# A change to a kernel

A Trainium2 kernel in raw Bass. Each change is traced through the code before it is run; then its result is given, and at the end why.

## The inputs

From the reference program:

~~~python
kernel_name = 'mk_flamingo_gated_d2_seqx_r8_9332f6'
~~~

The reference program's inputs, by name, type and shape:

~~~text
x: float32 [16, 128, 128]
ctx_512: float32 [16, 77, 64]
g_xattn: float32 [2]
g_ffn: float32 [2]
L0_xattn_Wq: float32 [128, 128]
L0_xattn_Wkv: float32 [256, 64]
L0_xattn_Wo: float32 [128, 128]
L0_ffn_gate_w: float32 [128, 8]
L0_ffn_w1: float32 [8, 128, 512]
L0_ffn_w2: float32 [8, 512, 128]
L1_xattn_Wq: float32 [128, 128]
L1_xattn_bq: float32 [128]
L1_xattn_Wk: float32 [64, 128]
L1_xattn_bk: float32 [128]
L1_xattn_Wv: float32 [64, 128]
L1_xattn_bv: float32 [128]
L1_xattn_Wo: float32 [128, 128]
L1_xattn_bo: float32 [128]
L1_ffn_Wr: float32 [8, 128]
L1_ffn_br: float32 [8]
L1_ffn_W1: float32 [8, 512, 128]
L1_ffn_b1: float32 [8, 512]
L1_ffn_W2: float32 [8, 128, 512]
L1_ffn_b2: float32 [8, 128]
L1_ffn_gamma: float32 [128]
L1_ffn_beta: float32 [128]
~~~

## The kernel

This version passes the check below. Parts that the changes do not touch are left out, as marked.

~~~python
from contextlib import ExitStack
import concourse.bass as bass
from concourse import mybir
F32 = mybir.dt.float32
I32 = mybir.dt.int32
U32 = mybir.dt.uint32
BF16 = mybir.dt.bfloat16
ALU = mybir.AluOpType
ACT = mybir.ActivationFunctionType
AX = mybir.AxisListType
P = 128
B = 16
D = 128
T = 128
KL = 77
C = 64
H = 16
HD = D // H
E = 8
F = 512
FC = F // P
EPS = 1e-5
SCALE = HD ** -0.5
NTOK = B * T
# ... lines 25 to 28 left out
UN = 4
G = 4
# ... lines 31 to 39 stand in the diff
L_LOADS = ((0, 2), (2, 4), (4, 8), (8, 12), (12, 16))
L_ADDS = (2, 5, 7, 10, 13, 14, 15)
class Step:
# ... lines 43 to 46 left out
    def at(self, mult, add=0):
        v = self.c * mult + add
        return v if self.i is None else self.i * (UN * mult) + v
    def lap(self, n, mult, add=0):
        v = (self.c // n) * mult + add
        return v if self.i is None else self.i * (UN // n * mult) + v
    def slot(self, n):
        return self.c % n
class Stage:
    def __init__(self, sem, n, every=1, base=0):
        self.sem, self.n, self.every, self.base = sem, n, every, base
    def wait(self, eng, b, k=None):
        v = b.lap(self.every, self.n, self.base + (self.n if k is None else k))
# ... lines 60 to 81 left out
def build(nc, a, out):
    ctx = ExitStack()
    with ctx:
        def sb(name, shape, dt=F32):
            return ctx.enter_context(nc.sbuf_tensor(name, shape, dt))
        def sem(name):
            return ctx.enter_context(nc.semaphore(name))
        x = sb("x", [P, B * D])
        xfa = sb("xfa", [P, B, ROW])
        wa1 = sb("wa1", [P, E * F])
        wa2 = sb("wa2", [P, E * F])
# ... lines 93 to 101 stand in the diff
        def part(user, p, n, dt=F32):
            words = n if dt == F32 else n // 2
# ... lines 104 to 108 left out
        probs = [[part("attention", M, NC * T) for g in range(G)] for r in range(2)]
        q_s = [part("attention", P, T) for r in range(2)]
        mxs = part("attention", P, T, BF16)
        den = part("attention", P, T)
        ons = part("attention", P, T)
        xn = [sb(f"xn{r}", [P, D]) for r in range(2)]
        xnT = sb("xnT", [P, T])
# ... lines 116 to 119 left out
        mxp = [sb(f"mxp{r}", [P, P], BF16) for r in range(2)]
# ... lines 121 to 173 left out
        lrs = sb("lrs", [P, 4, B])
        ident = sb("ident", [P, P])
# ... lines 176 to 183 stand in the diff
        wide = sb("wide", [P, 512], BF16)
        mhalf = sb("mhalf", [P, 4])
# ... lines 186 to 198 left out
        wk = [sb(f"wk{l}", [C + 1, D]) for l in range(2)]
        wv = [sb(f"wv{l}", [C + 1, D]) for l in range(2)]
# ... lines 201 to 217 left out
        bank = [ctx.enter_context(nc.psum_tensor(f"bank{i}", [P, 512], F32)) for i in range(8)]
# ... lines 219 to 232 left out
        def hear(eng, name):
            eng.wait_ge(told[name], 1)
        def say(ins, name):
            ins.then_inc(told[name], 1)
        counts = {e: 0 for e in own}
        def linker(eng, name):
            def link(ins):
                counts[name] += 1
                ins.then_inc(own[name], 1)
                eng.wait_ge(own[name], counts[name])
# ... lines 243 to 247 left out
        both = {k: sem(f"s_{k}") for k in ONE | PAIR}
# ... lines 249 to 275 left out
            return 0 <= b.c < B
        def steps(step, more=lambda s: None):
# ... lines 278 to 290 stand in the diff
            return ap[:, :].rearrange("p (g r) -> p g r", g=G)[:, :, o:o + G]
        def live_pair(b):
# ... lines 293 to 295 left out
        LATE = [
            (wq[1][:, :], a["L1_xattn_Wq"]), (wo[1][:, :], a["L1_xattn_Wo"]),
            (wk[1][0:C, :], a["L1_xattn_Wk"]), (wk[1][C:C + 1, :], row(a["L1_xattn_bk"])),
            (wv[1][0:C, :], a["L1_xattn_Wv"]), (wv[1][C:C + 1, :], row(a["L1_xattn_bv"])),
# ... lines 300 to 303 left out
            (bet[:, :], a["L1_ffn_beta"].partition_broadcast(P)),
            (b1_in[:, :], a["L1_ffn_b1"].rearrange("e (c p) -> (e c) p", p=P)),
# ... lines 306 to 319 stand in the diff
        def _(sp):
            def load(dst, src, key):
                sp.dma_start(dst, src).then_inc(ld[key], 16)
# ... lines 323 to 333 left out
            def load_rest():
# ... lines 335 to 337 left out
                with nc.allow_non_contiguous_dma(reason="two biases of 128 numbers, reordered"):
                    for dst, src in LATE:
# ... lines 340 to 343 left out
            def attention():
                S = layers[1]
                for c in range(B):
                    s = Step(c)
                    S["cmb"].wait(sp, s.back(UN))
                    for k in range(2):
                        sp.dma_start(ob[s.slot(UN)][:, k, :], o_dram[0][k * NTOK + c * T:k * NTOK + (c + 1) * T, :])\
                            .then_inc(s_ob[s.slot(UN)], 16)
            def load_tiles(l):
# ... lines 353 to 358 left out
                def tile(t):
# ... lines 360 to 365 left out
                    sp.dma_start(xg[t.slot(UN)][:, :], xg_dram[bass.ds(r, P), :]).then_inc(s_xg[l][t.slot(UN)], 16)
# ... lines 367 to 382 left out
            for g, (lo, hi) in enumerate(L_LOADS):
                for k in range(2):
                    sp.dma_start(obx[:, k, lo:hi, :], pair_rows(k, lo, hi)).then_inc(l_row[g], 16)
# ... lines 386 to 394 left out
        def _(pool):
            link = linker(pool, "pool")
            def fill(out_, pattern, base, mult, keep=ALU.not_equal, value=1.0):
                link(pool.affine_select(out=out_, in_=out_, compare_op=keep, fill=value, base=base,
                                        pattern=pattern, channel_multiplier=mult))
            def iota(out_, pattern, base, mult):
                pool.iota(out_, pattern=pattern, base=base, channel_multiplier=mult,
# ... lines 402 to 406 left out
            fill(ident[:, :], [[-1, P]], 0, 1)
            tell(pool, "ident")
            link(pool.memset(rows[:, :, :], 1.0))
            fill(rows[:, :, :], [[-HD, G], [-32, G]], 0, 1, ALU.is_ge, 0.0)
            fill(rows[:, :, :], [[HD, G], [32, G]], HD - 1, -1, ALU.is_ge, 0.0)
            link(pool.memset(zero_row[:, :], 0.0))
            tell(pool, "rows")
# ... lines 414 to 421 stand in the diff
            pair = ident[:, :].rearrange("p (g a j) -> p g a j", g=G, a=8)
            four = of_head[:, 0:4 * G].rearrange("p (g j) -> p g j", g=G)
            two = of_head[:, 4 * G:6 * G].rearrange("p (g j) -> p g j", g=2)
            one = of_head[:, 6 * G:7 * G]
# ... lines 426 to 432 stand in the diff
            def constants():
                link(pool.memset(bo_3[:, :], 0.0))
                link(pool.memset(tri[:, :], 1.0))
                fill(tri[:, :], [[1, P]], 0, -1, ALU.is_gt, 0.0)
                link(pool.memset(onesb[:, :], 1.0))
                link(pool.memset(lt8[:, :, :], 1.0))
                fill(lt8[:, :, :], [[1, E], [-1, E]], 0, 0, ALU.is_ge, 0.0)
# ... lines 440 to 444 left out
                iota(tok[:, :], [[T, B]], 0, 1)
# ... lines 446 to 454 left out
            def attention(l):
# ... lines 456 to 463 left out
                def step(s):
                    b4, b6, b7 = (s.back(n) for n in (4, 6, 7))
                    if live_pair(b4):
# ... lines 467 to 469 left out
                        for j in range(2):
                            pool.tensor_scalar(xfa[:, b4.c - 1 + j, 0:D], x[:, seq(b4.back(1 - j))], fmv[:, j, 0:1],
                                               frs[:, j, 1:2], ALU.subtract, ALU.mult).then_inc(S["f2"].sem, 1)
                    if live(s) and s.c % 2 == 0:
# ... lines 474 to 479 left out
                        pool.tensor_tensor(q_, mv[:, :, 0], r_, ALU.mult).then_inc(rs.sem, 1)
                        rs.wait(pool, of, 3)
                        pool.tensor_scalar(nq, q_, -1.0, None, ALU.mult).then_inc(rs.sem, 1)
                    ready = b6 if b6.c == B - 1 else b7
                    if live_pair(ready) and (ready.c == B - 1) == (ready is b6):
# ... lines 485 to 489 left out
            def scatter_tiles(l):
                S = layers[l]
                def tile(t):
# ... lines 493 to 495 left out
                    pool.indirect_dma_start(
                        out=o_dram[l], in_=o_sb[t.slot(UN)][:, :], in_offset=None,
                        out_offset=bass.IndirectOffsetOnAxis(ap=ids[t.slot(UN)][:, :], axis=0),
                    ).then_inc(s_os[l][t.slot(UN)], 16)
# ... lines 500 to 531 stand in the diff
                if l == 0:
                    end_phase(pool)
                    pool.wait_ge(phase, 8)
            def finish(b):
                pool.wait_ge(l_nrm, b + 1)
                pool.tensor_tensor(nrm[:, b, :], nrm[:, b, :], gam[:, :], ALU.mult).then_inc(l_gam, 1)
# ... lines 538 to 541 left out
            for n, (lo, hi) in enumerate(L_GROUPS):
                eps_, r_ = (lrs[:, k, lo:hi] for k in range(2))
                pool.wait_ge(l_mv, hi)
                pool.tensor_scalar(eps_, lmv[:, lo:hi, 1], EPS, None, ALU.add).then_inc(l_rs, 1)
                pool.wait_ge(l_rs, 2 * n + 1)
                pool.tensor_tensor(r_, eps_, mhalf[:, 0:hi - lo], ALU.pow).then_inc(l_rs, 1)
# ... lines 548 to 552 left out
        def _(pe):
            link = linker(pe, "pe")
            def mm(out_, lhsT, rhs, start=True, stop=True):
                return pe.matmul(out_, lhsT, rhs, start=start, stop=stop)
            def tr(out_, in_, n, idn=ident):
                return pe.transpose(out_, in_, idn[0:n, 0:n])
            def unread(o, n):
                for _ in range(n):
                    mm(o, wide[:, 0:P], wide[:, 0:o.shape[1]])
# ... lines 562 to 573 stand in the diff
            def both_hear(*names):
                for n in names:
                    hear(pe, n)
            def set_up():
                hear(pe, "wide")
                unread(bank[1][:, :], 10)
                hear(pe, "ident")
                pe.wait_ge(ld["w0"], 16 * 3)
                tr(bank[0][:, 0:P], w_nat[:, 0, :], P)
                tr(bank[0][0:C, P:2 * P], wkv_nat[:, 0, :], P)
                say(tr(bank[0][0:C, 2 * P:3 * P], wkv_nat[:, 1, :], P), "wT")
                pe.wait_ge(ld["ctx"], 16)
                for b in range(B):
                    ins = tr(bank[2 + b // 6][0:C, b % 6 * KL:(b % 6 + 1) * KL], ctx_nat[:, b, :], KL)
                    if b % 6 == 5 or b == B - 1:
                        say(ins, f"ctxT{b // 6}")
                unread(bank[1][:, :], 3)
                hear(pe, "w")
                hear(pe, "ctxS0")
                keys(0, 0, bank[5], "a")
                keys(0, 0, bank[0], "d")
                for g in (1, 2):
                    hear(pe, f"ctxS{g}")
                    keys(0, g, bank[5 + g])
                say(tr(bank[3][:, 0:P], w_nat[:, 1, :], P), "woT")
            def more(l):
# ... lines 600 to 612 stand in the diff
                        pe.wait_ge(ld["w1"], 16 * len(LATE))
                        S["ex"].wait(pe, Step(B - 1))
                        tr(bank[2][:, 308:308 + E], wr_nat[:, :], E)
                        say(tr(bank[2][:, 316:316 + FC * E], b1_in[:, :], FC * E), "gate1")
                        for g in range(3):
                            keys(1, g, bank[g])
                    if s >= B + 2:
# ... lines 620 to 626 stand in the diff
                        unread(bank[2][:, :], 4)
                    if s == B + 3:
# ... lines 629 to 634 left out
                def at(s):
                    if l == 0:
                        first(s)
# ... lines 638 to 641 left out
            def turn(g):
                src = (wb1 if g < E else wb2)[:, g % E * F:(g % E + 1) * F]
                if g >= 4:
                    pe.wait_ge(w_copied, g - 3)
                for c in range(FC):
                    ins = tr(bank[g % 4][:, c * P:(c + 1) * P], src[:, c * P:(c + 1) * P], P)
                ins.then_inc(w_turned, 1)
            def attention(l):
                S = layers[l]
                def score_bank(g):
                    return bank[(4, 5, 0, 1)[g]]
                def scores_for_max(b):
# ... lines 654 to 660 stand in the diff
                        both_hear(*kept(l, b.c // 6))
# ... lines 662 to 669 stand in the diff
                    for c in range(NC):
                        for g in range(G):
                            rows32 = slice(32 * g, 32 * g + 32)
                            mm(score_bank(g)[0:M, c * T:(c + 1) * T], kz[rows32, b.c, c, :],
                               q_s[b.slot(2)][rows32, :], c == 0, False)
                def turn_max(b):
# ... lines 676 to 682 stand in the diff
                    for g in (2, 3, 0, 1):
                        rows32 = slice(32 * g, 32 * g + 32)
                        mm(score_bank(g)[0:M, 0:NC * T], less[rows32, :, :],
                           mxs[rows32, :].unsqueeze(1).to_broadcast([32, NC, T]), False, True).then_inc(S["st"].sem, 1)
                def values(b):
# ... lines 688 to 707 stand in the diff
                            ins = mm(bank[6][32 * g:32 * g + 32, T:2 * T], keep[:, c, :],
                                     probs[b.slot(2)][g][:, c * T:(c + 1) * T], c == 0, c == NC - 1)
                    ins.then_inc(S["pv"].sem, 1)
                def logits(b):
# ... lines 712 to 714 left out
                    for j in range(2):
                        ins = mm(bank[7][:, 256 + E * j:256 + E * (j + 1)], xfT[:, j * P:(j + 1) * P], gate[l][:, :])
                    ins.then_inc(S["lg"].sem, 1)
                def step(s):
# ... lines 719 to 721 left out
                    if live(b3):
                        values(b3)
# ... lines 724 to 731 stand in the diff
                        logits(b5)
                    if live_pair(b6):
                        S["f3"].wait(pe, b6, 8)
                        if l == 0 and b6.c == 1:
                            hear(pe, "consts")
                        r0, r1 = bank[7][:, 272:280], bank[7][:, 280:288]
                        mm(r0, tri[:, :], mb[:, 0, :], True, False)
                        mm(r0, onesb[:, :], cum[:, :], False, True)
                        mm(r1, tri[:, :], mb[:, 1, :], True, False)
# ... lines 741 to 747 stand in the diff
                    if live(b3):
                        S["rc"].wait(pe, b3)
                        o = bank[6][:, 2 * T:3 * T]
                        if l == 1:
                            mm(o, onesb[0:65, :], bo_3[:, :], True, False)
                        mm(o, ons[:, :], wo[l][:, :], l == 0, True).then_inc(S["wo"].sem, 1)
                    if live(b2):
                        less_max(b2)
                    if live(s):
                        S["xn"].wait(pe, s)
                        tr(bank[4][:, NC * T:NC * T + P], xn[s.slot(2)][:, :], P).then_inc(S["t1"].sem, 1)
# ... lines 759 to 766 stand in the diff
                        ins.then_inc(S["t2"].sem, 1)
                return step
            def experts(l):
                S = layers[l]
                e_reg = [pe.alloc_register(f"expert{l}_{k}") for k in range(UN)]
                def load_expert(t):
                    apart(pe)
                    pe.reg_load(e_reg[t.slot(UN)], r_exp[0:1, bass.ds(t.at(1), 1)])
                def expert_of(t):
                    return pe.snap(e_reg[t.slot(UN)], min_val=0, max_val=(E - 1) * F)
                def step(s):
                    t1, t2 = s.back(1), s.back(2)
                    if tile_live(s):
                        s_xg[l].wait(pe, s)
                        S["xtc"].wait(pe, s.back(1))
                        tr(bank[0][:, 0:P], xg[s.slot(UN)][:, 0:D], P).then_inc(S["xt"].sem, 1)
                        load_expert(s)
                    if tile_live(t1):
# ... lines 785 to 788 left out
                        for c in range(FC):
                            ins = mm(bk[:, c * P:(c + 1) * P], w1s[t1.slot(2)][:, c * P:(c + 1) * P],
                                     xgT[t1.slot(2)][:, :])
                        ins.then_inc(S["m1"].sem, 1)
                    if tile_live(t2):
                        S["oc"].wait(pe, t2.back(2))
                        bk, e2 = bank[5 + t2.slot(2)], expert_of(t2)
                        for c in range(FC):
                            S["act"].wait(pe, t2, c + 1)
                            ins = mm(bk[:, 0:D], hidT[t2.slot(2)][:, c * P:(c + 1) * P],
                                     wa2[:, bass.ds(e2 + c * D, D)], c == 0, c == FC - 1)
                        ins.then_inc(S["m2"].sem, 1)
                return step
            set_up()
            for l in range(2):
                S = layers[l]
                steps(attention(l), more(l))
                S["f4"].wait(pe, Step(B - 1), 6)
# ... lines 807 to 827 stand in the diff
                pipeline(pe, NT, 8, 2, experts(l))
                if l == 0:
# ... lines 830 to 833 left out
        def _(act):
            link = linker(act, "act")
            def copy(out_, in_):
                return act.activation(out_, in_, ACT.Copy)
            def masked(l, g, js, src, half=""):
                hear(act, f"k{l}_{g}{half}")
                r = k_rows(g)
                for j in js:
                    dst, n = k_of(r, j)
                    link(act.activation(dst, windows(src[:, :], n), ACT.Identity,
# ... lines 844 to 855 left out
            def more(l):
                def first(s):
# ... lines 858 to 880 left out
            def turn(g):
                act.wait_ge(w_turned, g + 1)
                dst = (wa1 if g < E else wa2)[:, g % E * F:(g % E + 1) * F]
                copy(dst, bank[g % 4][:, :]).then_inc(w_copied, 1)
            def attention(l):
# ... lines 886 to 890 left out
                def step(s):
# ... lines 892 to 895 left out
                    if live(b1):
                        S["q"].wait(act, b1)
                        S["st"].wait(act, b3)
                        if l == 0:
                            ins = act.activation(q_s[b1.slot(2)][:, :], bank[5][:, NC * T:NC * T + P], ACT.Copy, scale=SCALE)
                        else:
                            ins = act.activation(q_s[b1.slot(2)][:, :], bank[5][:, NC * T:NC * T + P], ACT.Identity,
                                                 scale=SCALE, bias=bqs[:, :])
                        ins.then_inc(S["qe"].sem, 1)
                    if live(s):
                        S["rs1"].wait(act, Step(s.c | 1))
                        S["t1"].wait(act, s.back(2))
                        r = s.slot(2)
                        act.activation(xn[r][:, :], x[:, seq(s)], ACT.Identity, scale=rstd[:, 1, r:r + 1],
                                       bias=rstd[:, 3, r:r + 1]).then_inc(S["xn"].sem, 1)
# ... lines 911 to 917 stand in the diff
                        if live(s):
# ... lines 919 to 921 left out
                    if live(s):
                        S["t1"].wait(act, s)
                        S["q"].wait(act, b1)
                        copy(xnT[:, :], bank[4][:, NC * T:NC * T + P]).then_inc(S["c1"].sem, 1)
                    if live_pair(b4):
                        S["t2"].wait(act, b4)
                        S["lg"].wait(act, b4.back(2))
                        copy(xfT[:, :], bank[7][:, 0:2 * P]).then_inc(S["c2"].sem, 1)
                return step
            def experts(l):
# ... lines 932 to 934 left out
                def step(s):
                    if tile_live(s):
                        S["xt"].wait(act, s)
                        S["m1"].wait(act, s.back(2))
                        copy(xgT[s.slot(2)][:, :], bank[0][:, 0:P]).then_inc(S["xtc"].sem, 1)
                    t = s.back(1)
                    if tile_live(t):
# ... lines 942 to 946 left out
                        else:
                            act.reg_load(c_reg[t.slot(UN)], r_col[0:1, bass.ds(t.at(1), 1)])
                            e4 = act.snap(c_reg[t.slot(UN)], min_val=0, max_val=(E - 1) * FC)
                            for c in range(FC):
                                act.activation(hid[:, c * P:(c + 1) * P], bk[:, c * P:(c + 1) * P], func,
                                               bias=b1_cols[:, bass.ds(e4 + c, 1)]).then_inc(S["act"].sem, 1)
# ... lines 953 to 967 left out
            for n, (lo, hi) in enumerate(L_GROUPS):
                act.wait_ge(l_nq, n + 1)
                for b in range(lo, hi):
# ... lines 971 to 973 left out
        def _(_dve):
            dve = nc.vector
            link = linker(dve, "dve")
            def bc3(ap, n):
                return ap.unsqueeze(1).to_broadcast([P, n, ap.shape[1]])
            def inner(ap, n):
                return ap.unsqueeze(2).to_broadcast([P, ap.shape[1], n])
            def masked(g, js, src, half=""):
                hear(dve, f"k0_{g}{half}")
                r = k_rows(g)
                for j in js:
                    dst, n = k_of(r, j)
# ... lines 986 to 999 stand in the diff
                link(dve.tensor_copy(wq[0][:, :], bank[0][:, 0:P]))
                link(dve.tensor_copy(wv[0][0:C, :], bank[0][0:C, 2 * P:3 * P]))
                tell(dve, "w")
                hear(dve, "rows")
                link(dve.tensor_reduce(mask[:, :], rows[:, :, :], AX.X, ALU.max))
                tell(dve, "mask")
            def more(l):
                def first(s):
                    if s == 0:
                        masked(0, (2, 3), bank[0], "d")
# ... lines 1010 to 1023 stand in the diff
                        first(s)
                        next_layer(s)
                return at
            def late():
# ... lines 1028 to 1036 left out
                link(dve.tensor_scalar(bqs[:, :], bq[:, :], SCALE, None, ALU.mult))
                link(dve.tensor_scalar(gam[:, :], gam[:, :], tg[:, 3:4], None, ALU.mult))
                link(dve.tensor_scalar(bet[:, :], bet[:, :], tg[:, 3:4], None, ALU.mult))
                tell(dve, "late")
            def norm_stats(stage_, b, src, st_, mv_, k0):
                apart(dve)
                dve.bn_stats(st_, src).then_inc(stage_.sem, 1)
# ... lines 1044 to 1046 left out
            def attention(l):
                S = layers[l]
                def stats_of(n):
                    if l == 1:
                        cm = S["cmb"]
                        s_ob.wait(dve, n)
                        for k in range(2):
                            if k:
                                cm.wait(dve, n, 1)
                            dve.scalar_tensor_tensor(x[:, seq(n)], ob[n.slot(UN)][:, k, :],
                                                     w01g[:, 2 * n.c + k:2 * n.c + k + 1], x[:, seq(n)],
                                                     ALU.mult, ALU.add).then_inc(cm.sem, 1)
                        cm.wait(dve, n, 2)
                    elif n.c % 4 == 0:
                        dve.wait_ge(ld[f"x{n.c // 4}"], 16)
                    S["rs1"].wait(dve, Step((n.c | 1) - 2))
                    norm_stats(S["ln1"], n, x[:, seq(n)], stats[n.slot(2)][:, :], mv[:, n.slot(2), :], 0)
                def maxima(b):
                    r = b.slot(2)
                    S["mp"].wait(dve, b.back(2))
# ... lines 1067 to 1073 stand in the diff
                    S["mx"].wait(dve, b)
                    S["mt"].wait(dve, b.back(2))
                    if l == 0 and b.c == 0:
                        hear(dve, "less")
                    dve.tensor_copy(hi, m).then_inc(S["mp"].sem, 1)
                    S["mp"].wait(dve, b, 1)
                    dve.tensor_tensor(by_group(mxp[r], G), m, hi, ALU.subtract).then_inc(S["mp"].sem, 1)
                def step(s):
# ... lines 1082 to 1086 left out
                        maxima(b2)
                    if live(b3):
# ... lines 1089 to 1100 stand in the diff
                        dve.tensor_tensor(ons[:, :], bank[6][:, 0:T], den[:, :], ALU.mult).then_inc(rc.sem, 1)
                        if l == 0 and b3.c == 0:
                            hear(dve, "tg")
                        S["wo"].wait(dve, b3)
                        dve.scalar_tensor_tensor(x[:, seq(b3)], bank[6][:, 2 * T:3 * T], tg[:, l:l + 1], x[:, seq(b3)],
                                                 ALU.mult, ALU.add).then_inc(S["x2"].sem, 1)
# ... lines 1107 to 1115 left out
                    if live_pair(b5):
                        f3 = S["f3"]
                        if l == 0 and b5.c == 1:
                            hear(dve, "consts")
# ... lines 1120 to 1142 left out
                    if live_pair(b6):
# ... lines 1144 to 1166 left out
                        dve.tensor_tensor(wv_[:, :, 1], wv_[:, :, 0], gexp[:, :], ALU.mult).then_inc(f4.sem, 1)
# ... lines 1168 to 1204 left out
            def experts(l):
                S = layers[l]
                w_reg = [dve.alloc_register(f"w_expert{l}_{k}") for k in range(UN)]
                def step(s):
                    if tile_live(s):
# ... lines 1210 to 1213 left out
                        dve.tensor_copy(w1s[s.slot(2)][:, :], wa1[:, bass.ds(e, F)]).then_inc(S["wc"].sem, 1)
                    t = s.back(1)
                    if tile_live(t):
# ... lines 1217 to 1220 left out
                        one = bass.ds(t.at(1), 1)
                        dve.tensor_scalar(idf[:, 0:1], xg[r][:, D + 1:D + 2], t_e[:, one], float(NTOK),
                                          ALU.not_equal, ALU.mult).then_inc(idt.sem, 1)
# ... lines 1224 to 1226 left out
                        dve.tensor_scalar(ids[r][:, :], idf[:, 1:2], t_valid[:, one], t_alt[:, one],
                                          ALU.mult, ALU.add).then_inc(idt.sem, 1)
                    t = s.back(2)
                    if tile_live(t):
# ... lines 1231 to 1233 left out
                        o, src = o_sb[t.slot(UN)][:, :], bank[5 + t.slot(2)][:, 0:D]
                        if l == 0:
                            ins = dve.tensor_copy(o, src)
                        else:
                            e = dve.snap(w_reg[t.slot(UN)], min_val=0, max_val=(E - 1) * F)
                            ins = dve.tensor_tensor(o, src, b2_rows[:, bass.ds(e, D)], ALU.add)
                        ins.then_inc(S["oc"].sem, 1)
                return step
            set_up()
            for l in range(2):
                link(dve.memset(cum[:, :], 0.0))
                if l == 1:
                    link(dve.tensor_scalar(w01g[:, :], w01[:, :], tg[:, 2:3], None, ALU.mult))
                steps(attention(l), more(l))
                S = layers[l]
                S["f4"].wait(dve, Step(B - 1))
# ... lines 1250 to 1258 stand in the diff
                    dve.wait_ge(ld["bias"], 16)
                pipeline(dve, NT, 8, 2, experts(l))
# ... lines 1261 to 1265 left out
                else:
                    xv = x[:, :].rearrange("p (b d) -> p b d", b=B)
                    link(dve.tensor_tensor(xv, xv, bet[:, :].unsqueeze(1).to_broadcast([P, B, D]), ALU.add))
                    dve.sem_inc(l_bet, 1)
            def shift(n):
                lo, hi = L_GROUPS[n]
                dve.wait_ge(l_rs, 2 * n + 2)
                dve.scalar_tensor_tensor(lrs[:, 3, lo:hi], lmv[:, lo:hi, 0], -1.0, lrs[:, 1, lo:hi],
                                         ALU.mult, ALU.mult).then_inc(l_nq, 1)
# ... lines 1275 to 1277 left out
            for b in range(B + 1):
                if b < B:
                    dve.wait_ge(l_row[[b < hi for lo, hi in L_LOADS].index(True)], 32)
                    dve.scalar_tensor_tensor(mix[:, b, :], obx[:, 0, b, :], w01[:, 2 * b:2 * b + 1],
                                             xfa[:, b, 0:D], ALU.mult, ALU.add).then_inc(l_sum, 1)
# ... lines 1283 to 1285 left out
                if b < B:
                    dve.wait_ge(l_sum, 3 * b + 1)
                    dve.scalar_tensor_tensor(mix[:, b, :], obx[:, 1, b, :], w01[:, 2 * b + 1:2 * b + 2],
                                             mix[:, b, :], ALU.mult, ALU.add).then_inc(l_sum, 1)
# ... lines 1290 to 1294 left out
                for c in L_ADDS:
                    hi = [h for l_, h in L_GROUPS if c < h][0]
# ... lines 1297 to 1317 left out
~~~

## The check

Each version is built for the chip and then run in the instruction-level simulator with its race detector on. The run must end, and the outputs must be finite and agree with the reference within bounds. A version can fail by a data race, a semaphore race, a deadlock, NaN or inf, wrong values, a read of memory that it has not written, or a refusal by the build. The simulator fills memory that was never written with NaN and refuses most reads of bytes that still belong to an earlier tile. The race detector takes semaphore waits and drains, with what follows from them, as order. Queue order serves between TensorE's matmuls and transposes, except in the row-tile case below; on another engine it does not order a compute instruction's write after an earlier compute instruction's read, whatever the distance. It also counts as data races, when nothing orders them, two engines on one PSUM bank and 32-partition quadrant, reads included; two matmuls from different row tiles of one tiling mode into one bank and quadrant; and two Pool instructions in which different Q7 cores both read or both write the same 16 partitions, the cores being counted from each operand's start partition. A wait on an engine's compute instruction covers its earlier compute instructions. Most reads of SBUF or PSUM bytes last written under another tensor's name are refused, padding included.

## Change 1, to the kernel above

~~~diff
--- before.py
+++ after.py
@@ -31,9 +31,10 @@
 NC = 3
 KC = 27
 KS = 25
-M = G * KC
-V_EARLY = ((), ((0, 1), (1, 2), (2, 3), (3, 0)), ((4, 6), (5, 7)), ((6, 7),), ((7, 7),))
-VE = sum(len(v) for v in V_EARLY)
+SL = 32
+M = G * SL
+W = NC * G * KC
+VE = 4
 DEEP = 6
 ROOM = 4000
 L_GROUPS = ((0, 2), (2, 6), (6, 10), (10, 14), (14, 16))
@@ -93,9 +94,8 @@
         wb1 = sb("wb1", [P, E * F])
         wb2 = sb("wb2", [P, E * F])
         ctx_nat = sb("ctx_nat", [KL, B, C])
-        ctxT = sb("ctxT", [C + 1, B * KL])
+        ctxT = sb("ctxT", [C + 1, B * KL + SL])
         kz = sb("kz", [P, B, NC, M])
-        cx = [sb(f"cx{r}", [C + 1, NC, M]) for r in range(UN)]
         v_s = sb("v_s", [M, B, NC, D])
         room = sb("room", [P, ROOM])
         taken = {"attention": 0, "experts": 0}
@@ -176,8 +176,9 @@
         identb = sb("identb", [P, P], BF16)
         tri = sb("tri", [P, P], BF16)
         onesb = sb("onesb", [P, P], BF16)
-        less = sb("less", [P, G, KC], BF16)
+        less = sb("less", [P, G, SL], BF16)
         keep = sb("keep", [M, NC, G * HD])
+        keep_v = sb("keep_v", [M, NC, G, G * HD])
         of_head = sb("of_head", [P, 7 * G])
         rows = sb("rows", [P, G, G])
         mask = sb("mask", [P, G])
@@ -278,13 +279,11 @@
             for s in range(B + DEEP):
                 step(Step(s))
                 more(s)
-        def windows(ap, n, repeat=None):
-            mid = [[KL, n]] if repeat is None else []
-            rep = [] if repeat is None else [[0, repeat]]
-            return bass.AP(ap.tensor, ap.offset, [ap.ap[0], *mid, [KS, NC], *rep, [1, KC]])
+        def windows(ap, n):
+            return bass.AP(ap.tensor, ap.offset, [ap.ap[0], [KL, n], [KS, NC], [1, KC]])
         def k_of(l_rows, j):
             lo, hi = l_rows.start // KL, l_rows.stop // KL
-            return kz[:, lo:hi, :, j * KC:(j + 1) * KC], hi - lo
+            return kz[:, lo:hi, :, j * SL:j * SL + KC], hi - lo
         def k_rows(g):
             return slice(6 * g * KL, min(6 * g + 6, B) * KL)
         def by_group(ap, o):
@@ -306,14 +305,8 @@
         ]
         w_turned, w_copied = sem("w_turned"), sem("w_copied")
         v_made, v_kept = sem("v_made"), sem("v_kept")
-        c_made, c_kept = sem("c_made"), sem("c_kept")
-        cx_made = sem("cx_made")
-        def late_chunks(s):
-            n = 2 * (s - len(V_EARLY))
-            return [(VE + i // NC, i % NC, o) for i, o in ((n, bank[6][:, 3 * T:4 * T]), (n + 1, bank[7][:, 288:288 + T]))
-                    if 0 <= i < NC * (B - VE)]
-        def late_count(s):
-            return min(max(2 * (s + 1 - len(V_EARLY)), 0), NC * (B - VE))
+        def late_batch(s):
+            return s + 1 if VE <= s + 1 < B and s >= 3 else None
         def tile_live(t):
             return t.i is not None or 0 <= t.c < NT
         @block.sync
@@ -414,8 +407,10 @@
             link(pool.memset(keep[:, :, :], 1.0))
             for lo, hi, first in ((0, 1, 0), (1, NC, KC - KS)):
                 part_ = keep[:, lo:hi, :].rearrange("p c (j d) -> p c j d", j=G)
-                fill(part_, [[0, hi - lo], [-KC, G], [0, HD]], -first, 1, ALU.is_ge, 0.0)
-                fill(part_, [[0, hi - lo], [KC, G], [0, HD]], KC - 1, -1, ALU.is_ge, 0.0)
+                fill(part_, [[0, hi - lo], [-SL, G], [0, HD]], -first, 1, ALU.is_ge, 0.0)
+                fill(part_, [[0, hi - lo], [SL, G], [0, HD]], KC - 1, -1, ALU.is_ge, 0.0)
+            link(pool.tensor_copy(keep_v[:, :, :, :], keep[:, :, :].unsqueeze(2).to_broadcast([M, NC, G, G * HD])))
+            link(pool.memset(kz[:, :, :, :].rearrange("p b c (j k) -> p (b c j) k", j=G)[:, :, KC:SL], 0.0))
             tell(pool, "keep")
             link(pool.memset(mhalf[:, :], -0.5))
             link(pool.tensor_copy(identb[:, :], ident[:, :]))
@@ -426,7 +421,8 @@
             link(pool.tensor_tensor(four, pair[:, :, 0, :], pair[:, :, 1, :], ALU.add))
             link(pool.tensor_tensor(two, four[:, 0:2, :], four[:, 2:4, :], ALU.add))
             link(pool.tensor_tensor(one, two[:, 0, :], two[:, 1, :], ALU.add))
-            link(pool.tensor_scalar(less[:, :, :], one.unsqueeze(2).to_broadcast([P, G, KC]), -1.0, None, ALU.mult))
+            link(pool.memset(less[:, :, :], 0.0))
+            link(pool.tensor_scalar(less[:, :, 0:KC], one.unsqueeze(2).to_broadcast([P, G, KC]), -1.0, None, ALU.mult))
             for r in range(2):
                 link(pool.memset(mxp[r][:, :], 0.0))
             tell(pool, "less")
@@ -500,32 +496,11 @@
                 pipeline(pool, NT, UN, 0, tile)
                 for r in range(UN):
                     pool.wait_ge(s_os[l][r], s_os[l].done[r] + 16 * len(range(r, NT, UN)))
-            def spread(n):
-                if 4 <= n < VE + 4:
-                    pool.wait_ge(v_made, n - 3)
-                elif VE + 4 <= n < B + 4:
-                    pool.wait_ge(c_made, NC * (n - 3 - VE))
-                elif n >= B + 4:
-                    pool.wait_ge(v_made, VE + n - 3 - B)
-                src = ctxT[:, n % B * KL:(n % B + 1) * KL]
-                pool.tensor_copy(cx[n % UN][:, :, :].rearrange("p c (j k) -> p c j k", j=G), windows(src, 1, G))\
-                    .then_inc(cx_made, 1)
-            SPREADS = {0: (0, 1, 2, 3), 1: (4, 5), 2: (6, 7), 3: (8, 9), 4: (10, 11), 8: (12,), 9: (13,), 11: (14,), 12: (15,),
-                       B + 1: (B, B + 1), B + 2: (B + 2, B + 3), B + 3: (B + 4, B + 5), B + 4: (B + 6, B + 7)}
             def more(s):
                 if s == 0:
-                    hear(pool, "ones")
-                    for g in range(3):
-                        hear(pool, f"ctxS{g}")
-                for n in SPREADS.get(s, ()):
-                    spread(n)
-                if s == 2:
                     constants()
             for l in range(2):
                 steps(attention(l), more if l == 0 else lambda s: None)
-                if l == 0:
-                    for b in range(8, B):
-                        spread(B + b)
                 end_phase(pool)
                 pool.wait_ge(phase, 4 + 8 * l)
                 scatter_tiles(l)
@@ -562,12 +537,12 @@
             def keys(l, g, o, half=""):
                 r = k_rows(g)
                 say(mm(o[:, 0:r.stop - r.start], wk[l][:, :], ctxT[:, r]), f"k{l}_{g}{half}")
-            def v_chunk(l, b, c, o):
-                return mm(o[0:M, :], cx[b % UN][:, c, :], wv[l][:, :])
             def vals(l, b, o):
-                pe.wait_ge(cx_made, B * l + b + 1)
+                cols = wv[l][:, :].rearrange("p (g j d) -> p g j d", g=G, j=G)
                 for c in range(NC):
-                    ins = v_chunk(l, b, c, o[:, c * D:(c + 1) * D])
+                    rows32 = ctxT[:, b * KL + c * KS:b * KL + c * KS + SL]
+                    for j in range(G):
+                        ins = mm(o[SL * j:SL * (j + 1), c * G * HD:(c + 1) * G * HD], rows32, cols[:, :, j, :])
                 ins.then_inc(v_made, 1)
             def kept(l, g):
                 return ("kza0_0", "kzd0_0") if (l, g) == (0, 0) else ("kzd0_2",) if (l, g) == (0, 2) else (f"kza{l}_{g}",)
@@ -600,13 +575,9 @@
                 def first(s):
                     if s == 0:
                         unread(bank[2][:, :], 4)
-                    waits = {3: "kzd0_0", 2: "woS", 4: "kza0_1", 5: "kzd0_2"}
-                    for b, o in V_EARLY[s] if s < len(V_EARLY) else ():
-                        if b in waits:
-                            hear(pe, waits[b])
-                        if b > 5:
-                            pe.wait_ge(v_kept, b)
-                        vals(0, b, bank[o])
+                    if s == 1:
+                        for b in range(VE):
+                            vals(0, b, bank[2][:, b * NC * G * HD:])
                 def next_layer(s):
                     S = layers[0]
                     if s == B + 2:
@@ -620,7 +591,7 @@
                         for j in range(2):
                             b = 2 * (s - B - 2) + j
                             if b >= 2:
-                                pe.wait_ge(v_kept, VE + b - 1)
+                                pe.wait_ge(v_kept, B + b - 1)
                             vals(1, b, bank[3 + j])
                 def turn_next(s):
                     if l == 1 and s < 2:
@@ -654,7 +625,7 @@
                     S["qe"].wait(pe, b)
                     if l == 0 and b.c == 0:
                         hear(pe, "woS")
-                        pe.wait_ge(v_kept, 4)
+                        pe.wait_ge(v_kept, VE)
                     if l == 1 and b.c == 0:
                         hear(pe, "gate1S")
                     if b.c % 6 == 0:
@@ -662,8 +633,8 @@
                     S["ex"].wait(pe, b.back(1), 2)
                     for g in range(G):
                         rows32 = slice(32 * g, 32 * g + 32)
-                        mm(bank[g][:, 0:NC * M], q_s[b.slot(2)][rows32, :],
-                           kz[rows32, b.c, :, :]).then_inc(S["sc"].sem, 1)
+                        mm(bank[g][:, 0:W], q_s[b.slot(2)][rows32, :],
+                           kz[rows32, b.c, :, :].rearrange("p c (j k) -> p (c j) k", j=G)[:, :, 0:KC]).then_inc(S["sc"].sem, 1)
                 def scores(b):
                     S["mx"].wait(pe, b, 2)
                     S["qe"].wait(pe, Step(min(b.c + 1, B - 1)))
@@ -676,7 +647,7 @@
                     S["mp"].wait(pe, b)
                     if l == 0 and b.c == 0:
                         hear(pe, "less")
-                    tr(bank[3][:, NC * M:NC * M + T // 2].bitcast(BF16), mxp[b.slot(2)][:, :], P, identb)\
+                    tr(bank[3][:, W:W + T // 2].bitcast(BF16), mxp[b.slot(2)][:, :], P, identb)\
                         .then_inc(S["mt"].sem, 1)
                 def less_max(b):
                     S["mtc"].wait(pe, b)
@@ -688,20 +659,19 @@
                     S["ex"].wait(pe, b)
                     S["x2"].wait(pe, b.back(1))
                     if l == 0:
-                        pe.wait_ge(v_kept, max(min(b.c + 1, VE), 5))
-                        if b.c >= VE:
-                            pe.wait_ge(c_kept, NC * (b.c - VE + 1))
+                        pe.wait_ge(v_kept, b.c + 1)
                     elif b.c == 0:
-                        pe.wait_ge(v_kept, VE + B)
+                        pe.wait_ge(v_kept, 2 * B)
                     for c in range(NC):
                         for g in range(G):
                             mm(bank[6][32 * g:32 * g + 32, 0:T], v_s[:, b.c, c, 32 * g:32 * g + 32],
                                probs[b.slot(2)][g][:, c * T:(c + 1) * T], c == 0, c == NC - 1)
-                def more_values(s, k):
-                    for vb, vc, o in late_chunks(s.c)[k:k + 1]:
-                        pe.wait_ge(v_kept, VE)
-                        pe.wait_ge(cx_made, vb + 1)
-                        v_chunk(0, vb, vc, o).then_inc(c_made, 1)
+                def more_values(s):
+                    if late_batch(s.c) is not None:
+                        if late_batch(s.c) == VE:
+                            hear(pe, "kzd0_2")
+                        pe.wait_ge(v_kept, late_batch(s.c))
+                        vals(0, late_batch(s.c), bank[7][:, 288:])
                 def weights(b):
                     for c in range(NC):
                         for g in range(G):
@@ -724,8 +694,6 @@
                     if live(b1):
                         S["c1"].wait(pe, b1)
                         mm(bank[5][:, NC * T:NC * T + P], wq[l][:, :], xnT[:, :]).then_inc(S["q"].sem, 1)
-                    if l == 0:
-                        more_values(s, 0)
                     if live(b3):
                         weights(b3)
                     if live_pair(b5):
@@ -741,7 +709,7 @@
                         mm(r1, onesb[:, :], mb[:, 0, :], False, False)
                         mm(r1, onesb[:, :], cum[:, :], False, True).then_inc(S["rk"].sem, 1)
                     if l == 0:
-                        more_values(s, 1)
+                        more_values(s)
                     if live(b2):
                         scores(b2)
                         turn_max(b2)
@@ -759,8 +727,7 @@
                     if live_pair(b4):
                         S["f2"].wait(pe, b4)
                         if l == 0:
-                            pe.wait_ge(v_kept, VE)
-                            pe.wait_ge(c_kept, late_count(s.c))
+                            pe.wait_ge(v_kept, min(s.c + 2, B))
                         S["f4"].wait(pe, b4.back(2), 1)
                         for j in range(2):
                             ins = tr(bank[7][:, j * P:(j + 1) * P], xfa[:, b4.c - 1 + j, 0:D], P)
@@ -807,21 +774,15 @@
                 say(mm(bank[7][:, 0:E], onesb[:, :], cum[:, :]), f"count{l}")
                 if l == 0:
                     layers[0]["x2"].wait(pe, Step(B - 1))
-                    free = {9: VE + 7, 10: VE + 8, 15: VE + 9}
-                    names = {11: "kza1_0", 12: "kza1_1", 14: "gate1S"}
-                    for b, o in ((8, 5), (9, 3), (10, 4), (11, 0), (12, 1), (13, 6), (14, 2), (15, 5)):
-                        if b in free:
-                            pe.wait_ge(v_kept, free[b])
-                        if b in names:
-                            hear(pe, names[b])
-                        vals(1, b, bank[o])
+                    for b in range(8, B):
+                        vals(1, b, bank[5 if b < 13 else 6][:, (b - 8) % 5 * NC * G * HD:])
                     pe.wait_ge(ld["wa1"], 16)
                     pe.wait_ge(ld["wa2"], 16)
                 else:
                     for g in range(6, 2 * E):
                         turn(g)
                 if l == 0:
-                    pe.wait_ge(v_kept, VE + 11)
+                    pe.wait_ge(v_kept, B + 8)
                 unread(bank[4][:, :], 12)
                 end_phase(pe)
                 pe.wait_ge(phase, 4 + 8 * l)
@@ -911,7 +872,7 @@
                     if live(b2):
                         S["mt"].wait(act, b2)
                         S["st"].wait(act, b3)
-                        copy(mxs[:, :], bank[3][:, NC * M:NC * M + T // 2].bitcast(BF16)).then_inc(S["mtc"].sem, 1)
+                        copy(mxs[:, :], bank[3][:, W:W + T // 2].bitcast(BF16)).then_inc(S["mtc"].sem, 1)
                         S["pv"].wait(act, b2.back(2))
                         exps(b2, 2, 1)
                         exps(b2, 3, 2)
@@ -986,14 +947,16 @@
                     link(dve.tensor_scalar(dst, windows(src[:, :], n), mask[:, j:j + 1], None, ALU.mult))
                 tell(dve, f"kzd0_{g}")
             def values_kept(b, src):
-                dve.tensor_tensor(v_s[:, b, :, :].rearrange("p c (g e) -> p c g e", g=G),
-                                  src[0:M, 0:NC * D].rearrange("p (c g e) -> p c g e", c=NC, g=G),
-                                  keep[:, :, :].unsqueeze(2).to_broadcast([M, NC, G, G * HD]), ALU.mult)\
+                dve.tensor_tensor(v_s[:, b, :, :].rearrange("p c (g j d) -> p (c g) j d", g=G, j=G),
+                                  src[:, 0:NC * G * HD].rearrange("p (q d) -> p q d", d=HD).unsqueeze(2)
+                                  .to_broadcast([M, NC * G, G, HD]),
+                                  keep_v[:, :, :, :].rearrange("p c g (j d) -> p (c g) j d", j=G), ALU.mult)\
                     .then_inc(v_kept, 1)
             def set_up():
                 link(dve.memset(wk[0][C:C + 1, :], 0.0))
                 link(dve.memset(wv[0][C:C + 1, :], 0.0))
                 link(dve.memset(ctxT[C:C + 1, :], 1.0))
+                link(dve.memset(ctxT[0:C, B * KL:B * KL + SL], 0.0))
                 tell(dve, "ones")
                 hear(dve, "wT")
                 link(dve.tensor_copy(wk[0][0:C, :], bank[0][0:C, P:2 * P]))
@@ -1010,14 +973,15 @@
                         hear(dve, "keep")
                     if s == 2:
                         masked(2, range(G), bank[7])
-                    for b, o in V_EARLY[s] if s < len(V_EARLY) else ():
-                        dve.wait_ge(v_made, b + 1)
-                        values_kept(b, bank[o])
+                    if s == 1:
+                        dve.wait_ge(v_made, VE)
+                        for b in range(VE):
+                            values_kept(b, bank[2][:, b * NC * G * HD:])
                 def next_layer(s):
                     if s >= B + 2:
                         for j in range(2):
                             b = 2 * (s - B - 2) + j
-                            dve.wait_ge(v_made, VE + b + 1)
+                            dve.wait_ge(v_made, B + b + 1)
                             values_kept(b, bank[3 + j])
                 def at(s):
                     if l == 0:
@@ -1067,7 +1031,7 @@
                     for g in range(G):
                         S["sc"].wait(dve, b, g + 1)
                         dve.tensor_reduce(mx[r][:, G * g:G * g + G],
-                                          bank[g][:, 0:NC * M].rearrange("p (c j k) -> p j c k", c=NC, j=G),
+                                          bank[g][:, 0:W].rearrange("p (c j k) -> p j c k", c=NC, j=G),
                                           AX.XY, ALU.max).then_inc(S["mx"].sem, 1)
                     m = mx[r][:, :].rearrange("p (i j) -> p i j", i=G)
                     hi = by_group(mxp[r], 0)
@@ -1089,12 +1053,9 @@
                         rc = S["rc"]
                         S["pv"].wait(dve, b3)
                         dve.reciprocal(den[:, :], bank[6][:, T:2 * T]).then_inc(rc.sem, 1)
-                    for vb, vc, o in late_chunks(s.c) if l == 0 else ():
-                        dve.wait_ge(c_made, NC * (vb - VE) + vc + 1)
-                        dve.tensor_tensor(v_s[:, vb, vc, :].rearrange("p (g e) -> p g e", g=G),
-                                          o[0:M, :].rearrange("p (g e) -> p g e", g=G),
-                                          keep[:, vc, :].unsqueeze(1).to_broadcast([M, G, G * HD]), ALU.mult)\
-                            .then_inc(c_kept, 1)
+                    if l == 0 and late_batch(s.c) is not None:
+                        dve.wait_ge(v_made, late_batch(s.c) + 1)
+                        values_kept(late_batch(s.c), bank[7][:, 288:])
                     if live(b3):
                         rc.wait(dve, b3, 1)
                         S["wo"].wait(dve, b3.back(1))
@@ -1250,9 +1211,9 @@
                 S["x2"].wait(dve, Step(B - 1))
                 route(l)
                 if l == 0:
-                    for b, o in ((8, 5), (9, 3), (10, 4), (11, 0), (12, 1), (13, 6), (14, 2), (15, 5)):
-                        dve.wait_ge(v_made, VE + b + 1)
-                        values_kept(b, bank[o])
+                    for b in range(8, B):
+                        dve.wait_ge(v_made, B + (13 if b < 13 else B))
+                        values_kept(b, bank[5 if b < 13 else 6][:, (b - 8) % 5 * NC * G * HD:])
                 end_phase(dve)
                 dve.wait_ge(phase, 4 + 8 * l)
                 if l == 1:
~~~

### Trace

1. Inventory, in diff order.
   - Constants: SL=32, M=128, W=324, VE=4.
   - Buffers: `ctxT` gains 32 columns, `kz` grows through M, `cx` goes, `less` widens, `keep_v` is new.
   - `windows` loses `repeat`; `k_of` steps by SL. `c_made`, `c_kept` and `cx_made` go; `late_batch` arrives.
   - Pool: new `keep` fills, `keep_v` copy, `kz` pad memset, `less` memset; `spread` removed; `constants()` at s==0.
   - PE: `vals` as 12 matmuls of 32 by 32; first four batches in bank 2, late ones in bank 7 from column 288, layer 1's in banks 3/4, then 5/6. `scores_for_max` reads 0:KC, and `v_kept` thresholds change.
   - ACT: `mxs` column W. DVE: `values_kept` rewritten, pad memset of `ctxT`, new waits.

2. Is the value arithmetic right? `rows32 = ctxT[:, b*KL+c*KS : +SL]` is [65,32]. `cols[:, :, j, :]` takes wv columns g*32+j*8+d, 32 in all. The output is partitions 32j..32j+31, columns c*32+g*8+d. DVE views 0:96 as q=c*4+g with d=8, broadcasts over j', and multiplies by `keep_v`. `keep` is 1 only for p-32j in [first,26]. Thus v_s[32j+k, c, g*32+j*8+d] is the value of head (g,j), and all other j' and lanes 27..31 are zero. This matches the old layout on the new slots.

3. Out-of-range or unwritten context? Batch 15, chunk 2 starts at 1155+50=1205 and ends at 1237; the tensor has 1264 columns. Row C is set to 1.0 across the full width; rows 0:C of the pad are zeroed before `tell(dve, "ones")`, each through `link`. PE hears "w", told later by the same engine. Batch 5 reads to column 467, in group 1, but PE heard ctxS0..2 in `set_up`. All bytes are finite and ordered.

4. Operand rules. `values_kept` has three free dims on each operand: [12,4,8], with steps 8,0,1 for the PSUM input. Only one input is PSUM. `(c g)` merges because 128=4*32. The matmul outputs start at 0/32/64/96 with 32 rows each; K=65 from partition 0 gives no second row tile. Score lhsT now has 128 columns, the array's limit. Pool's `keep_v` copy is SBUF only, with the same partitions on both sides.

5. Are `kz` pads ready for `scores(0)`? The wait on "less" is later, in `turn_max`. However `scores_for_max(0)` has `pe.wait_ge(v_kept, VE)`; `values_kept` needs `hear(dve, "keep")`, and Pool tells "keep" after the linked `kz` memset. So the chain Pool, DVE, PE closes it. The mask writes touch only j*32..j*32+26, disjoint from 27..31. Pad scores are 0, `less` is 0 there, exp gives 1, and zero rows of `v_s` and `keep` cancel it.

6. Maxima: rhs [32,12,27] is 324 columns; DVE splits 0:W as c=3, j=4, k=27. Transpose scratch sits at 324..387 of bank 3, the old place on PE and ACT alike.

7. First batches. PE more(1): four `vals` at columns 0,96,192,288 of bank 2, ending at 384. DVE waits `v_made`>=4, then makes v_kept 4. The next PE write of bank 2 is `scores_for_max(0)`, behind v_kept>=4. Could that come in step 1 and deadlock? `live(b2)` pairs with `maxima(b2)`, and the old code also waited there for four batches made in more(1), so it lies in step 2.

8. Late batches: s=3 gives 4, s=8 gives 9, s=14 gives 15, s=15 none. PE waits v_kept>=s+1, met by DVE step s-1; DVE waits v_made>=s+2. No cycle. `values(b)` wants b+1=s-2, already present. At s=5 the `xfa` transposes want v_kept 7; batch 6 is kept in DVE's step 5 before it needs anything from those transposes.

9. Bank 7 conflicts. Entry at s=3: keys group 2 is read by DVE in more(2), closed by `hear(pe, "kzd0_2")`. Even s: logits(b5) precede more_values; DVE reads 288: first, after v_made, and logits later in its queue. Before step s+1's vals, PE passes `f3.wait(b6, 8)`, which follows that logits work. Odd s: ranks, then vals; transposes wait v_kept s+2 and f4 of b6. ACT's `xfT` copy follows t2, so DVE's read of 288: is over; the following vals come after logits, whose own wait (presumably c2) is not printed. First_mm in bank 7 falls between complete rank groups, so no open sum is lost.

10. Which waits left with removed blocks? Old `vals(0,4)` used bank 6 after hearing "kza0_1"; old `values(0)` then waited v_kept>=5. Now `values(0)` writes bank 6 in step 3 behind ex(0), and "kza0_1" is heard by PE only for batch 6. ACT reads bank 6 in its masked group 1. Is that read before ex(0), made in ACT step 2? If it is placed in ACT set_up, more(0) or more(1), ex(0) covers it; if in more(2), nothing does. Lines 858 to 880, which decide this, are left out. This place stays open. Banks 0 and 3 keep their guards: `kept(0,0)` and "woS".

11. Layer 1. s=18..21 gives b 0..7 in banks 3/4. For b=2 the wait is v_kept 17, i.e. batch 0 kept; for b=7 it is 22, batch 5 kept. Banks 3/4 at s=18 follow `values(15)` with its full ex wait. Tail: batches 8..12 fill bank 5 to column 480, 13..15 fill bank 6 to 288. DVE waits 29 before bank 5 and 32 before bank 6, so no PE write overlaps its reads. Bank 6's earlier reader is closed by `x2.wait(Step(B-1))`. `unread(bank[4])` waits 24, batch 7 kept. Layer 1 values want 32, the final count.

12. Pool: `constants()` at s==0 shows no wait in its printed lines; part is left out. Space: kz +3840, keep_v +1536, ctxT +128, less +40, cx -5184, net +360 bytes per partition; the full total cannot be formed.

13. Weighing: layout, counts and bank 7 order hold on the printed lines. The riskiest new access among those traced is PE's read of the `kz` pads, closed by `pe.wait_ge(v_kept, VE)` behind `hear(dve, "keep")`. The remaining risk is ACT's read of bank 6 against `values(0)`, a possible data race if that read sits late; its place nearer the start is likelier, since DVE takes group 2 at s==2 and ACT must take group 0 before its first q. The forecast is a pass.

Verdict before the run: it passes the check (chance of passing: 69 in 100).

### Result

The version passed the check. It also gave the right result on a Trainium2 chip.

## Why change 1 passed

A near version failed with a data race:

~~~text
PsumBankConflict: PSUM bank conflict (core 0): DVE READ(bank2) and the earlier PE WRITE(bank2) both use PSUM bank 2, partitions 0-31, and nothing orders them: the earlier instruction is PE instruction #77 and engine DVE is only synchronized with PE instructions through #56.
Prior Instruction I-1481 :  PE Matmult out=[dt.float32@bank2_set+256:[[512, 32], [1, 32]]] in=[dt.float32@wv0_set:[[128, 65], [32, 4], [1, 8]], dt.float32@ctxT_set+204:[[1264, 65], [1, 32]]] start_tensor_calc=True stop_tensor_calc=True tile_size=(128, 32) tile_position=(0, 0) 
[cut]
~~~

From that version to this one:

~~~diff
--- before.py
+++ after.py
@@ -975,6 +975,6 @@
                         masked(2, range(G), bank[7])
                     if s == 1:
+                        dve.wait_ge(v_made, VE)
                         for b in range(VE):
-                            dve.wait_ge(v_made, b + 1)
                             values_kept(b, bank[2][:, b * NC * G * HD:])
                 def next_layer(s):
@@ -1213,5 +1213,5 @@
                 if l == 0:
                     for b in range(8, B):
-                        dve.wait_ge(v_made, B + b + 1)
+                        dve.wait_ge(v_made, B + (13 if b < 13 else B))
                         values_kept(b, bank[5 if b < 13 else 6][:, (b - 8) % 5 * NC * G * HD:])
                 end_phase(dve)
~~~

The place where the near version broke is bank 2 in `more(1)`. PE packs four batches there, 96 columns each, and every batch's matmuls reach all four quadrants. DVE then reads the same bank batch by batch. `dve.wait_ge(v_made, VE)` holds its first read until all four batches are complete.

The near version waited `b + 1` inside the loop. Its message ties to that line. `ctxT_set+204` is 2*77 + 2*25 and `bank2_set+256` is 2*96 + 2*32, so the PE write is batch 2, chunk 2, j = 0. At 12 matmuls a batch, #77 is the ninth of batch 2 if #56 ends batch 0. The read is therefore likely batch 0's, made after `v_made` reached 1.

The columns are disjoint. The rule, from the message and the Trainium skill's page "PSUM — Partial Sum Buffer", goes by bank and 32-partition quadrant, not by address. That page measures such overlap as a hardware error on trn2.

The second hunk closes the same pattern in banks 5 and 6: 16 + 13 = 29 covers batches 8 to 12, and 32 covers 13 to 15. A failure there is likely under the old wait, but not run by itself.

The trace in hindsight. The forecast was right. Step 11 came nearest to the cause: it saw that 29 and 32 keep PE writes off DVE's reads of banks 5 and 6. Step 7 recorded the same full wait for bank 2 but did not say that it prevents a bank conflict, which is where the near version failed. Step 7's placing of `scores_for_max(0)` in step 2, step 9's "presumably c2" and step 10's ACT read of bank 6 rest on left-out lines. The pass settles for the checker that these accesses are ordered and that nothing deadlocks; it does not show by which line.

To carry over. When several small matmul outputs are packed into one PSUM bank, check that the reader's first wait covers every matmul written to that bank and quadrant that does not itself wait for the reader, not only the columns it reads.
